# A change to a kernel

A Trainium2 kernel in raw Bass. Each change is traced through the code before it is run; then its result is given, and at the end why.

## The inputs

The reference program's inputs, by name, type and shape:

~~~text
L0_attn_x: float32 [4, 512, 256]
L0_attn_Wx: float32 [512, 256]
L0_attn_Wz: float32 [512, 256]
L0_attn_WB: float32 [8192, 256]
L0_attn_WC: float32 [8192, 256]
L0_attn_Wdt: float32 [64, 256]
L0_attn_Wlam: float32 [64, 256]
L0_attn_Wth: float32 [4096, 256]
L0_attn_A_log: float32 [64]
L0_attn_Bn_w: float32 [128]
L0_attn_Cn_w: float32 [128]
L0_attn_B_bias: float32 [64, 128]
L0_attn_C_bias: float32 [64, 128]
L0_attn_Wout: float32 [256, 512]
L0_ffn_Wr: float32 [64, 256]
L0_ffn_Wg: float32 [64, 256, 96]
L0_ffn_Wu: float32 [64, 256, 96]
L0_ffn_Wd: float32 [64, 96, 256]
~~~

## The kernel

This version passes the check below. Parts that the changes do not touch are left out, as marked.

~~~python
from contextlib import ExitStack
import numpy as np
import concourse.bass as bass
from concourse import mybir
F32 = mybir.dt.float32
F32R = mybir.dt.float32r
I32, U32 = mybir.dt.int32, mybir.dt.uint32
ALU = mybir.AluOpType
ACT = mybir.ActivationFunctionType
AX_X = mybir.AxisListType.X
P = 128
BATCH, SEQ, D = 4, 512, 256
SG = 2
KD = D // P
# ... lines 15 to 17 left out
NH2 = BATCH // SG
# ... lines 19 to 22 left out
NH, HP, NS = 64, 8, 128
NP = NH // 2
CL = 64
NC = SEQ // CL
# ... lines 27 to 38 left out
        self.sem, self.first, self.unit = ctx.enter_context(nc.semaphore(name)), 1 + ahead, unit
        every.append(self)
    def at(self, n):
        return n * self.unit + self.first
def split_matmul(e, dst, pairs, start, stop):
    n, c, ins = len(pairs) * 3, 0, None
    for (ah, al), (mh, ml) in pairs:
        for a, m in ((ah, mh), (al, mh), (ah, ml)):
            ins = e.matmul(dst, a, m, start=start and c == 0, stop=stop and c == n - 1,
# ... lines 48 to 50 left out
def build(nc, x_in, w_gu, w_down, w_router, w_att, w_x, w_z, w_dtl, w_dth, a_log, w_out, bias_in, norm_w_in,
          rank_in, ident_in, cst_in, out):
    with ExitStack() as ctx:
# ... lines 54 to 60 left out
        def sb_in(c):
            return lambda name, shape, dt=F32: c.enter_context(nc.sbuf_tensor(name, shape, dt))
# ... lines 63 to 82 left out
        before, every = sb("before", [P, P], F32R), sb("every", [P, P], F32R)
        col = sb("col", [P, 2])
        with ExitStack() as ffn_ctx:
# ... lines 86 to 92 left out
            idx = sb("idx", [P, NH2 * RT * TOPK], U32)
            w8 = sb("w8", [P, NH2 * RT, TOPK])
            owner = sb("owner", [1, NH2 * NBK], I32)
            xt = sb("xt", [P, NH2 * RT, D])
            yk = xt[:, 0:RT, :]
            rank_raw = xt[:, RT:, :].rearrange("p t d -> p (t d)")[:, 0:2 * P + 2]
            xg = [xh[:, :, :].bitcast(F32).rearrange("p k (b d) -> p (k b) d", d=D), xl[:, :, :].bitcast(F32).rearrange("p k (b d) -> p (k b) d", d=D),
                  sb("xg2", [P, 4, D])]
            slot, nth, fourth = (sb(n, [P, RT * TOPK]) for n in ("slot", "nth", "fourth"))
            wd = [sb(f"wd{i}", [NI, D]) for i in range(NWD)]
# ... lines 103 to 105 left out
            ys = [sb(f"ys{i}", [P, 4, D]) for i in range(NYS)]
            acc = [sb(f"acc{i}", [P, D]) for i in range(2)]
# ... lines 108 to 116 left out
        xd, yd = ([nc.dram_tensor(f"{n}{i}", [SLOTS, D], F32, kind="Internal").ap() for i in range(NH2)] for n in ("xd", "yd"))
        watt_dram = nc.dram_tensor("watt_dram", [NP, P, 2, ATW], F32R, kind="Internal").ap().bitcast(F32)
# ... lines 119 to 153 left out
        ones = one[:, :].to_broadcast([P, SEQ])
# ... lines 155 to 169 left out
        row_dram = nc.dram_tensor("row_dram", [NP, 2, ROWW], F32, kind="Internal").ap()
        rr_dram = [nc.dram_tensor(f"rr_dram{i}", [8, SEQ], F32, kind="Internal").ap() for i in range(2)]
        a_const, a_x = arr("a_const"), arr("a_x")
        a_wgu, a_out = arr("a_wgu"), arr("a_out")
        a_zf, a_sc = [arr(f"a_zf{i}") for i in range(NH2)], [soft(f"a_sc{i}") for i in range(NH2)]
# ... lines 175 to 199 left out
        def layernorm_pe(e, r, streams):
# ... lines 201 to 211 left out
            for r, x, xc, sq, xn, h, l, std, rstd, mb, vb in runs:
                e.wait_ge(e_rstd.sem, e_rstd.at(r + 1))
                for t in range(TT):
                    ins = e.matmul(mb[:, t * P:(t + 1) * P], rstd[:, t:t + 1].to_broadcast([P, P]), ident[:, :], start=True, stop=True)
# ... lines 216 to 253 left out
        def route_pe(e, g, h, r):
# ... lines 255 to 274 left out
            for t in range(RT - 1):
                n = RT - 1 - t
                e.matmul(rkb[:, (t + 1) * NE:].rearrange("p (t n) -> p t n", n=NE), every[:, :],
                         chosen[:, t, :].unsqueeze(1).to_broadcast([P, n, NE]), start=False, stop=t == RT - 2, skip_group_check=True)
# ... lines 279 to 290 left out
        def route_dve(e, g, h, r):
# ... lines 292 to 300 left out
            wide = lambda a: a[:, :].unsqueeze(2).to_broadcast([P, RT, NE])
            per_expert = lambda a: a[:, :].unsqueeze(1).to_broadcast([P, RT, NE])
# ... lines 303 to 323 left out
            step(e.tensor_tensor_scan(cumb[:, :], col[:, 1:2].to_broadcast([P, NE]), nblk[:, :], 0.0, ALU.mult, ALU.add))
# ... lines 325 to 353 left out
        def scatter_pool(e, g, t):
            h = g % NH2
            if t == 0:
                e.wait_ge(e_idx.sem, e_idx.at(g + 1))
                e.wait_ge(e_xt.sem, e_xt.at(4 * (g + 1)))
                e.wait_ge(a_zf[h].sem, a_zf[h].at(8))
            for k in range(TOPK):
                c = (h * RT + t) * TOPK + k
                if h == 1:
                    e.wait_ge(e_hh.sem, e_hh.at((g - 1) * NBK + (t * TOPK + k) * 7 // 4))
                e.indirect_dma_start(xd[h], bass.IndirectOffsetOnAxis(idx[:, c:c + 1], 0), xt[:, h * RT + t, :], None).then_inc(a_sc[h].sem, 16)
        def gather_pool(e, g, t):
            h = g % NH2
            if t == 0:
                for i in range(NYS):
                    e.wait_ge(a_ys[i].sem, a_ys[i].at((NBK // 4 * (g + 1) - i + NYS - 1) // NYS))
                e.wait_ge(a_sc[0].sem, a_sc[0].at(RT * TOPK * (g // NH2 + 1)))
# ... lines 371 to 374 left out
        def combine_dve(e, g, t, k):
            h, u = g % NH2, g * RT + t
            w = w8[:, h * RT + t, k:k + 1]
            e.wait_ge(a_yk[k].sem, a_yk[k].at(u + 1))
            if k == 0:
                if u >= 2:
                    e.wait_ge(e_aT.sem, e_aT.at(u - 1))
                e.tensor_scalar(acc[u % 2][:, :], yk[:, k, :], w, None, ALU.mult).then_inc(e_cm.sem, 1)
            else:
                e.wait_ge(e_cm.sem, e_cm.at(u * TOPK + k))
                e.scalar_tensor_tensor(acc[u % 2][:, :], yk[:, k, :], w, acc[u % 2][:, :], ALU.mult, ALU.add).then_inc(e_cm.sem, 1)
        def token_pe(e, g, t):
# ... lines 387 to 389 left out
            for m in range(KD):
                ins = e.transpose(aTb[:, m * P:(m + 1) * P], acc[u % 2][:, m * P:(m + 1) * P], ident[:, :])
            ins.then_inc(e_aT.sem, 1)
        def token_dve(e, g, t):
            u, s, c = g * RT + t, (g % NH2) * SG + t // TT, slice(t % TT * P, t % TT * P + P)
            e.wait_ge(e_aT.sem, e_aT.at(u + 1))
            e.tensor_tensor(xs[:, s, :, c], xs[:, s, :, c], aTb[:, 0:D].rearrange("p (m c) -> p m c", m=KD), ALU.add).then_inc(e_xo.sem, 1)
        LB = NH2 * NBK
        def blocks_pe(e, c):
# ... lines 399 to 402 left out
            def x_in_feature_rows(n):
# ... lines 404 to 408 left out
                for k in range(KD):
                    ins = e.transpose(xTb[n % 2][:, k * P:(k + 1) * P], xg[f % NXG][:, n % 4, k * P:(k + 1) * P], ident[:, :])
# ... lines 411 to 423 left out
            def down(n):
# ... lines 425 to 428 left out
                e.matmul(dnb[n % 2][:, 0:D], hT[n % 2][:, :], wd[n % NWD][:, :], start=True, stop=True).then_inc(e_dn.sem, 1)
            e.wait_ge(e_w8.sem, e_w8.at(NH2 * (c + 1)))
            e.wait_ge(e_xt.sem, e_xt.at(4 * NH2 * (c + 1)))
# ... lines 432 to 434 left out
            for n in range(LB + 2):
                if n + 1 < LB:
                    x_in_feature_rows(n + 1)
                if n < LB:
                    gate_up(n, v[n % 4])
                if 0 <= n - 1 < LB:
                    h_in_rows(n - 1)
                if n >= 2:
                    down(n - 2)
                if n % 4 == 3 and n + 1 < LB:
                    v = owners(n + 1)
                if n % 16 == 8 and n > NBK + 16:
                    token_pe(e, NH2 * c, (n - NBK) // 16 - 1)
            token_pe(e, NH2 * c, RT - 1)
        def blocks_act(e, c):
            B = c * LB
            def feature_rows(n):
                e.wait_ge(e_xgT.sem, e_xgT.at(B + n + 1))
                if B + n >= 2:
                    e.wait_ge(e_gu.sem, e_gu.at(B + n - 1))
                e.activation(xgT[n % 2][:, :, :].rearrange("p k c -> p (k c)"), xTb[n % 2][:, 0:D], ACT.Copy).then_inc(e_xe.sem, 1)
            feature_rows(0)
            for n in range(LB):
                if n + 1 < LB:
                    feature_rows(n + 1)
                e.wait_ge(e_gu.sem, e_gu.at(B + n + 1))
                if B + n >= 2:
                    e.wait_ge(e_hh.sem, e_hh.at(B + n - 1))
                e.activation(sg[n % 2][:, :], gub[n % 2][:, 0:NI], ACT.Silu).then_inc(e_sl.sem, 1)
        def blocks_dve(e, c):
            B = c * LB
            def hidden(n):
                e.wait_ge(e_sl.sem, e_sl.at(B + n + 1))
                if B + n >= 2:
                    e.wait_ge(e_hTm.sem, e_hTm.at(B + n - 1))
                e.tensor_tensor(hh[n % 2][:, :], sg[n % 2][:, :], gub[n % 2][:, NI:NI2], ALU.mult).then_inc(e_hh.sem, 1)
            def hidden_rows(n):
                e.wait_ge(e_hTm.sem, e_hTm.at(B + n + 1))
                if B + n >= 2:
                    e.wait_ge(e_dn.sem, e_dn.at(B + n - 1))
                e.tensor_copy(hT[n % 2][:, :], hTb[0:NI, 0:P]).then_inc(e_hT.sem, 1)
            def y_out(n):
                e.wait_ge(e_dn.sem, e_dn.at(B + n + 1))
                f = (B + n) // 4
                if n % 4 == 0:
                    e.wait_ge(a_ys[f % NYS].sem, a_ys[f % NYS].at(f // NYS))
                e.tensor_copy(ys[f % NYS][:, n % 4, :], dnb[n % 2][:, 0:D]).then_inc(e_ys.sem, 1)
            for n in range(LB + 2):
                if n < LB:
                    hidden(n)
                if 0 <= n - 1 < LB:
                    hidden_rows(n - 1)
                if n >= 2:
                    y_out(n - 2)
                t = (n - NBK - LATE) // 16
                if n >= NBK + LATE and n % 2 == 1 and n < LB:
                    combine_dve(e, NH2 * c, t, (n - LATE) % 16 // 2)
                if n % 16 == 10 and n > NBK + 16:
                    token_dve(e, NH2 * c, (n - NBK) // 16 - 1)
            for k in range(TOPK - LATE // 2, TOPK):
                combine_dve(e, NH2 * c, RT - 1, k)
            token_dve(e, NH2 * c, RT - 1)
        LATE = 4
        by_four = lambda a, m: a[4 * P * m:4 * P * (m + 1), :].rearrange("(p b) d -> p (b d)", b=4)
        def blocks_sp(e, c):
            B = c * LB
            def owners(n):
                e.load(sp_regs, owner[0:1, n:n + 4])
                return [e.snap(v, min_val=0, max_val=NE - 1) for v in sp_regs]
            def load_x(q):
                h, m, r = q // (NBK // 4), q % (NBK // 4), B // 4 + q
                if m == 0:
                    e.wait_ge(a_sc[h].sem, a_sc[h].at(RT * TOPK * (c + 1)))
                if r >= NXG:
                    e.wait_ge(e_xgT.sem, e_xgT.at(4 * (r - NXG + 1)))
                e.dma_start(xg[r % NXG][:, :, :].rearrange("p b d -> p (b d)"), by_four(xd[h], m)).then_inc(a_xg[r % NXG].sem, 16)
            def load_down(n, v):
                if B + n >= NWD:
                    e.wait_ge(e_dn.sem, e_dn.at(B + n - NWD + 1))
                e.dma_start(wd[n % NWD][:, :], w_down[bass.ds(v, 1), :, :].rearrange("a i d -> (a i) d")).then_inc(a_wd[n % NWD].sem, 16)
            def store_y(q):
# ... lines 516 to 522 stand in the diff
            load_down(1, v[1])
            if c == 0:
                e.wait_ge(e_w8.sem, e_w8.at(NH2))
            load_x(0)
            load_x(1)
            for n in range(LB + 4):
                if n + 2 < LB:
                    if n % 4 == 2:
                        v = owners(n + 2)
                    load_down(n + 2, v[(n + 2) % 4])
                if n % 4 == 2 and n >= 6:
# ... lines 534 to 539 stand in the diff
                        presplit_store_sp(e, q - 2)
                    if n % 16 == 6:
                        presplit_load_sp(e, q)
        def presplit_load_sp(e, q):
            for i in range(2):
                e.wait_ge(a_pst[i].sem, a_pst[i].at(q))
                e.dma_start(pw_raw[i][:, :], w_att[q + i]).then_inc(a_praw[i].sem, 16)
        def presplit_store_sp(e, q):
            for i in range(2):
                e.wait_ge(e_plo.sem, e_plo.at(q + i + 1))
                e.dma_start(watt_dram[q + i, :, 0], pw_hi[i][:, :].bitcast(F32)).then_inc(a_pst[i].sem, 16)
                e.dma_start(watt_dram[q + i, :, 1], pw_raw[i][:, :]).then_inc(a_pst[i].sem, 16)
        def presplit_pool(e, q):
            for i in range(2):
                e.wait_ge(a_praw[i].sem, a_praw[i].at(q // 2 + 1))
                e.wait_ge(a_pst[i].sem, a_pst[i].at(q))
                e.tensor_copy(pw_hi[i][:, :], pw_raw[i][:, :]).then_inc(e_phi.sem, 1)
                e.wait_ge(e_phi.sem, e_phi.at(q + i + 1))
                e.tensor_tensor(pw_raw[i][:, :].bitcast(F32R), pw_raw[i][:, :], pw_hi[i][:, :].bitcast(F32), ALU.subtract).then_inc(e_plo.sem, 1)
        def ffn_pe(e, c, r):
            with e.Fori(0, NH2) as h:
                route_pe(e, h + NH2 * c, h, h * SG + r)
            blocks_pe(e, c)
            for t in range(RT):
                token_pe(e, NH2 * c + 1, t)
        def ffn_act(e, c, r):
            with e.Fori(0, NH2) as h:
                route_act(e, h + NH2 * c, h, h * SG + r)
            blocks_act(e, c)
        def ffn_dve(e, c, r):
            with e.Fori(0, NH2) as h:
                route_dve(e, h + NH2 * c, h, h * SG + r)
            blocks_dve(e, c)
            for t in range(RT):
                for k in range(TOPK):
                    combine_dve(e, NH2 * c + 1, t, k)
                token_dve(e, NH2 * c + 1, t)
        def ffn_pool(e, c):
            for t in range(RT):
                scatter_pool(e, NH2 * c, t)
            for t in range(RT):
                scatter_pool(e, NH2 * c + 1, t)
                if c == 0:
                    presplit_pool(e, 2 * t)
            for t in range(RT):
                gather_pool(e, NH2 * c, t)
                if c == 0:
                    presplit_pool(e, NP // 2 + 2 * t)
            for t in range(RT):
                gather_pool(e, NH2 * c + 1, t)
        def ffn_sp(e, c):
# ... lines 591 to 609 stand in the diff
        a_wb, a_th = [arr(f"a_wb{i}") for i in range(2)], [arr(f"a_th{i}") for i in range(2)]
        a_aw, a_tw = arr("a_aw"), arr("a_tw")
        e_th, e_tu, e_cum = ev("e_th", 1), ev("e_tu"), ev("e_cum")
        e_rnd, e_nfr, e_afr, e_cs = ev("e_rnd"), ev("e_nfr"), ev("e_afr"), ev("e_cs")
        e_xb, e_xcc = ev("e_xb"), ev("e_xcc", 2)
        e_t, e_R, e_D, e_xw, e_xp = ev("e_t", 6), ev("e_R"), ev("e_D"), ev("e_xw"), ev("e_xp")
        e_G, e_M, e_bte, e_bt = ev("e_G"), ev("e_M", 1), ev("e_bte"), ev("e_bt", 4)
        e_S, e_sm, e_H, e_Y, e_yev = ev("e_S", 1), ev("e_sm"), ev("e_H", 2), ev("e_Y", 3), ev("e_yev")
        e_pj, e_X, e_sqs, e_ssm, e_sr = ev("e_pj", 4), ev("e_X", 2), ev("e_sqs", 2), ev("e_ssm", 2), ev("e_sr")
        e_rl, e_p1, e_p2, e_p3, e_p4, e_p5, e_pc = (ev(n) for n in "e_rl e_p1 e_p2 e_p3 e_p4 e_p5 e_pc".split())
        e_z, e_sz, e_yT, e_gt, e_o = (ev(n) for n in "e_z e_sz e_yT e_gt e_o".split())
        W = [bank[4], bank[5], bank[6], bank[7]]
        XBANK = [bank[0], bank[1]]
        SSB, YB = bank[2], bank[3]
        pair_w = lambda w, i, k: [w[:, hl, (i * KD + k) * P:(i * KD + k + 1) * P] for hl in range(2)]
        xpair = [(xh[:, k, :], xl[:, k, :]) for k in range(KD)]
        y4 = lambda a: a.rearrange("p (k h d) -> p k h d", k=NC, h=2 * UN)
        xbanks = [bank[3], W[3], W[0], W[1]]
        def prep_pe(e, b, r):
            def inner(t):
                for k in range(KD):
                    ins = e.matmul(xbanks[t][:, :], xn[:, k, t * P:(t + 1) * P], wx_sb[:, k, :], start=k == 0, stop=k == KD - 1)
                ins.then_inc(e_p2.sem, 1)
            e.wait_ge(a_aw.sem, a_aw.at(6 * (b + 1)))
            for k in range(KD):
                ins = e.matmul(W[0][0:NH, :], wdth_sb[:, k, :], xn[:, k, 0:SEQ], start=k == 0, stop=k == KD - 1)
            for s in range(2):
                for t in range(TT):
                    for k in range(KD):
                        ins = e.matmul(W[1 + s][:, t * P:(t + 1) * P], xn[:, k, t * P + s:(t + 1) * P + s], wdtl_sb[:, k, :],
                                       start=k == 0, stop=k == KD - 1)
            ins.then_inc(e_p1.sem, 1)
            e.wait_ge(e_xl.sem, e_xl.at(KD * (b + 1)))
            A_pe(e, b * NP, 0, b * (NP // 2) + 1)
            inner(0)
            inner(1)
            ss_pe(e, b * NP, 0)
            A_pe(e, b * NP + 1, 1, b * (NP // 2) + 1)
            e.wait_ge(e_pd.sem, e_pd.at(b * PREP_STEPS + 3))
            inner(2)
            inner(3)
            ss_pe(e, b * NP + 1, 1)
            e.wait_ge(e_p4.sem, e_p4.at(b + 1))
            e.nop(nofuse=True)
            for k in range(NC):
                ins = e.matmul(W[2][CL:P, k * CL:(k + 1) * CL], dect[:, k * CL:(k + 1) * CL], ident[0:NH, 0:NH],
                               start=True, stop=True)
            ins.then_inc(e_p5.sem, 1)
            A_pe(e, b * NP + 2, 2, b * (NP // 2) + 2)
        def prep_act(e, b):
            e.wait_ge(e_p1.sem, e_p1.at(b + 1))
            parts = ((sp_e[0:NH, 0, :], W[0][0:NH, :]), (tok(sp_e, 1), steps_of(0)), (tok(sp_e, 2), steps_of(1)))
            for s in range(2):
                ins = e.activation(lamk[:, s], tail_of(s), ACT.Sigmoid)
            ins.then_inc(e_p3.sem, 1)
            for o, i in parts:
                ins = e.activation(o, i, ACT.Abs)
            ins.then_inc(e_pc.sem, 1)
            A_act(e, b * NP, 0, [0])
            e.wait_ge(e_pc.sem, e_pc.at(6 * b + 1))
            e.activation(hm(sp_e), hm(sp_e), ACT.Exp, scale=-1.0)
            e.activation(tm(sp_e), tm(sp_e), ACT.Exp, scale=-1.0).then_inc(e_pc.sem, 1)
            e.activation(neg_a[:, :], neg_a[:, :], ACT.Exp).then_inc(e_pc.sem, 1)
            A_act(e, b * NP, 0, [1])
            e.wait_ge(e_pc.sem, e_pc.at(6 * b + 3))
            e.activation(neg_a[:, :], neg_a[:, :], ACT.Copy, scale=-1.0).then_inc(e_pc.sem, 1)
            e.wait_ge(e_pu.sem, e_pu.at(b + 1))
            e.activation(hm(sp_l), hm(sp_u), ACT.Ln)
            e.activation(tm(sp_l), tm(sp_u), ACT.Ln).then_inc(e_pc.sem, 1)
            A_act(e, b * NP, 0, [2, 3])
            e.wait_ge(e_pc.sem, e_pc.at(6 * b + 5))
            e.wait_ge(e_p6.sem, e_p6.at(b + 1))
            e.activation(alpha, dth, ACT.Exp, scale=neg_a[:, 0:1]).then_inc(e_pc.sem, 1)
            A_act(e, b * NP + 1, 1, [0, 1])
            A_act(e, b * NP + 1, 1, [2, 3])
            e.wait_ge(e_p5.sem, e_p5.at(b + 1))
            src = W[2][CL:P, :].rearrange("p (k a q) -> p k q a", k=NC, a=2)
            e.activation(decay_t[CL:P, :, :, :], src, ACT.Copy).then_inc(e_p3.sem, 1)
        PREP_STEPS = 10
        e_pd, e_pu, e_p6 = ev("e_pd"), ev("e_pu"), ev("e_p6")
# ... lines 690 to 694 left out
        def prep_dve(e, b):
# ... lines 696 to 730 left out
            e.tensor_copy(end_rows[:, :, 1:NC], ends.unsqueeze(1).to_broadcast([NH, 32, NC - 1])).then_inc(e_p4.sem, 1)
# ... lines 732 to 738 left out
            wide = lambda a, t: a[:, t, :].unsqueeze(2).to_broadcast([P, NH, HP])
            for t in range(TT):
                e.wait_ge(e_p2.sem, e_p2.at(TT * b + t + 1))
                src = xbanks[t][:, :].rearrange("p (n d) -> p n d", n=NH)
                e.tensor_tensor(x1[:, :, t, :], src, wide(coef, t), ALU.mult)
                ins = e.tensor_tensor(x2[:, :, t, :], src, wide(gam, t), ALU.mult)
# ... lines 745 to 749 left out
        def attn_load_sp(e, b):
# ... lines 751 to 753 left out
            for dst, src in ((wx_sb, w_x), (wdtl_sb, w_dtl), (wdth_sb, w_dth),
                             (bias, bias_in), (norm_w, norm_w_in), (neg_a, a_log)):
                e.dma_start(dst[:], src).then_inc(a_aw.sem, 16)
# ... lines 757 to 761 left out
        def prep_sp(e, b):
            e.wait_ge(e_p4.sem, e_p4.at(b + 1))
            e.nop(nofuse=True)
            for a in range(2):
# ... lines 766 to 768 left out
                for kp in range(2):
                    dst = row_dram[:, kp, SEQ + a * (SEQ // 2):SEQ + (a + 1) * (SEQ // 2)]
                    s4 = hrow[r, SEQ:2 * SEQ].rearrange("p (t k c) -> p t k c", t=TT, k=2)
                    e.dma_start(dst.rearrange("q (t c) -> q t c", t=TT), s4[:, :, kp, :]).then_inc(a_roww.sem, 16)
# ... lines 773 to 778 left out
        def row_sp(e, dst, q, cols, sem):
            for a in range(2):
                src = row_dram[q] if isinstance(q, int) else row_dram[bass.ds(q, 1)].rearrange("a r w -> (a r) w")
                half = slice(CL * a, CL * a + CL)
                e.dma_start(dst[half, :], src[a:a + 1, cols].to_broadcast([CL, cols.stop - cols.start])).then_inc(sem, 16)
# ... lines 784 to 817 left out
        def A_pe(e, m, j, cnt, parts=range(4)):
            if parts[0] == 0:
                e.wait_ge(a_wb[j % 2].sem, a_wb[j % 2].at(cnt))
            for i in parts:
# ... lines 822 to 835 left out
        def A_act(e, m, j, parts=range(4)):
            if parts[0] == 0:
                e.wait_ge(e_t.sem, e_t.at(2 * (m - 3)))
            for i in parts:
# ... lines 840 to 860 left out
        def R_sp(e, gm, par, cnt):
# ... lines 862 to 873 left out
            for a in range(2):
                src = rr_dram[par].rearrange("(g a) t -> a g t", a=2)[a:a + 1]
                e.dma_start(rr_bc[par][CL * a:CL * a + CL, :, :], src.to_broadcast([CL, 4, SEQ])).then_inc(a_rr[par].sem, 16)
        def F_dve1(e, n, j, cnt):
# ... lines 878 to 881 left out
            for ty, dst in ((0, e_xb), (1, e_xcc)):
                r = rr_bc[par][:, (j % 2) * 2 + ty, :]
                both = xbc[j][:, 2 * ty:2 * ty + 2, :]
                e.tensor_tensor(both, both, r.unsqueeze(1).to_broadcast([P, 2, SEQ]), ALU.mult).then_inc(dst.sem, 1)
        def F_dve2(e, n, j, cnt):
# ... lines 887 to 893 left out
            dend = dk.rearrange("p (c w) -> p c w", w=CL)[:, :, CL - 1:CL].to_broadcast([P, 2 * TT, PW])
            e.scalar_tensor_tensor(xwp[p2][:, :].rearrange("p (c w) -> p c w", w=PW), dend, constant("last_row"),
                                             x1p[j][:, :].rearrange("p (c w) -> p c w", w=PW), ALU.add, ALU.mult).then_inc(e_xw.sem, 1)
        def F_dve3(e, n, j, q, types):
# ... lines 898 to 903 left out
            for ty in types:
                bias_of = lambda i: bias[:, bass.ds(q, 1) if not isinstance(q, int) else slice(q, q + 1), i:i + 1].rearrange("p a c -> p (a c)")
                for o, i in ((R, 2 * ty), (tmp, 2 * ty + 1)):
                    ins = e.scalar_tensor_tensor(o[:, 2 * ty:2 * ty + 2, :], X[:, i, :].unsqueeze(1).to_broadcast([P, 2, SEQ]),
# ... lines 908 to 917 left out
        def XP_act(e, n, j, q):
            e.wait_ge(e_Y.sem, e_Y.at(n - 3))
            for dst, src in ((x1p, x1), (x2p, x2)):
                v = src[:, bass.ds(2 * q, 2) if not isinstance(q, int) else slice(2 * q, 2 * q + 2), :, :]
                for k in range(2):
                    o = dst[j % 4][:, :].rearrange("p (c k d) -> p c k d", c=2 * TT, k=2)[:, :, k, :]
# ... lines 924 to 926 left out
        def K1_pe(e, p, j, with_F, with_T):
# ... lines 928 to 931 left out
            for a in range(2):
                dst, h = W[3 if a == 0 else 0], slice(CL * a, CL * a + CL)
                for k in range(NC):
                    o = dst[CL * (k % 2):CL * (k % 2) + CL, CL * (k // 2):CL * (k // 2) + CL]
# ... lines 936 to 1002 left out
        def Y_dve(e, p, q4, n, nfr_done):
# ... lines 1004 to 1008 left out
            dec = dec.rearrange("p k q a -> p k (q a)").unsqueeze(3).to_broadcast([CL, NC, 2 * UN, HP])
# ... lines 1010 to 1117 left out
        def turn_sp(e, b, it, first, last):
            N, Q, NB = b * NP + it * UN, it * UN, NP // UN
            for j in range(UN):
# ... lines 1121 to 1130 left out
                if not (last and j >= 1):
                    e.wait_ge(e_th.sem, e_th.at(n + 2))
                    e.nop(nofuse=True)
                    src = watt_dram[q + 3] if isinstance(q, int) else watt_dram[bass.ds(q + 3, 1)].rearrange("a p h w -> (a p) h w")
                    e.dma_start(th[(j + 1) % 2][:, :, :].bitcast(F32), src[:, :, BCW:]).then_inc(a_th[(j + 1) % 2].sem, 16)
                if not last:
                    e.wait_ge(e_pj.sem, e_pj.at(4 * (n + 3)))
                    e.nop(nofuse=True)
                    src = watt_dram[q + 4] if isinstance(q, int) else watt_dram[bass.ds(q + 4, 1)].rearrange("a p h w -> (a p) h w")
                    e.dma_start(wb[j % 2][:, :, :].bitcast(F32), src[:, :, 0:BCW]).then_inc(a_wb[j % 2].sem, 16)
# ... lines 1141 to 1227 left out
            e.wait_ge(e_sz.sem, e_sz.at(KI * (b + 1)))
            e.wait_ge(e_yev.sem, e_yev.at((b + 1) * (NP // UN)))
            for f in range(KI):
                for t in range(TT):
                    ins = e.transpose(bank[f][:, t * P:(t + 1) * P], ysb[:, t, f * P:(f + 1) * P], ident[:, :])
                ins.then_inc(e_yT.sem, 1)
            e.wait_ge(e_gt.sem, e_gt.at(KI * (b + 1)))
            for m in range(KD):
                for f in range(KI):
                    ins = e.matmul(bank[4 + m][:, :], wo_sb[:, f, m * P:(m + 1) * P], gated[:, f, :], start=f == 0, stop=f == KI - 1)
                ins.then_inc(e_o.sem, 1)
        def tail_dve(e, b, s):
            e.wait_ge(e_Y.sem, e_Y.at((b + 1) * NP))
            for f in range(KI):
                e.wait_ge(e_sz.sem, e_sz.at(KI * b + f + 1))
                e.wait_ge(e_yT.sem, e_yT.at(KI * b + f + 1))
                e.tensor_tensor(gated[:, f, :], silu_z[f], bank[f][:, :], ALU.mult).then_inc(e_gt.sem, 1)
            for m in range(KD):
                e.wait_ge(e_o.sem, e_o.at(KD * b + m + 1))
                e.tensor_tensor(stream(s)(m), stream(s)(m), bank[4 + m][:, :], ALU.add)
        NCONST = 4
        LNF = NH2 * SG
        seq_of = lambda a, n: a[n:n + 1, :, :, :].rearrange("a p k t -> (a p) k t")
        block = ctx.enter_context(nc.Block())
        def start_signals(e, n):
            for v in signals[n::5]:
                if v.first:
                    e.sem_inc(v.sem, v.first)
        @block.tensor
        def _(e):
            start_signals(e, 0)
            pe_regs.extend(e.alloc_register(f"pe_owner{i}") for i in range(4))
            e.wait_ge(a_const.sem, a_const.at(NCONST))
            e.wait_ge(e_init.sem, e_init.at(3))
            e.wait_ge(a_x.sem, a_x.at(BATCH))
            ffn_pe(e, 0, 0)
            end_phase(e, 0)
            with e.Fori(0, BATCH) as b:
                layernorm_pe(e, b + LNF, [stream(b)])
                e.wait_ge(e_xn.sem, e_xn.at(KD * (b + LNF + 1)))
                prep_pe(e, b, b + LNF)
                pairs_pe(e, b)
                tail_pe(e, b)
                end_phase(e, b + 1)
            ffn_pe(e, 1, LNF + BATCH)
            end_phase(e, BATCH + 1)
        @block.scalar
        def _(e):
            start_signals(e, 1)
            e.wait_ge(a_const.sem, a_const.at(NCONST))
            e.activation(before[:, :], rank_raw[:, 0:P], ACT.Copy)
            e.activation(every[:, :], rank_raw[:, P:2 * P], ACT.Copy)
            e.activation(col[:, :], rank_raw[:, 2 * P:], ACT.Copy).then_inc(e_init.sem, 1)
            e.wait_ge(e_init.sem, e_init.at(3))
            ffn_act(e, 0, 0)
            end_phase(e, 0)
            with e.Fori(0, BATCH) as b:
                layernorm_act(e, b + LNF, [stream(b)], b)
                prep_act(e, b)
                pairs_act(e, b)
                end_phase(e, b + 1)
            ffn_act(e, 1, LNF + BATCH)
            end_phase(e, BATCH + 1)
        @block.gpsimd
        def _(e):
            start_signals(e, 2)
            e.memset(mean_w[:, :], 1.0 / D)
            e.memset(xn[:, :, SEQ:], 0.0)
            e.memset(eps_nm[:, :], EPS_NORM)
            e.memset(magic[:, :], MAGIC)
            e.memset(half_pi[:, :], float(np.pi / 2))
            e.memset(eps_ln[:, :], EPS_LN).then_inc(e_init.sem, 1)
            ffn_pool(e, 0)
            end_phase(e, 0)
            with e.Fori(0, BATCH) as b:
                pairs_pool(e, b)
                end_phase(e, b + 1)
            ffn_pool(e, 1)
            end_phase(e, BATCH + 1)
        @block.vector
# ... lines 1308 to 1313 stand in the diff
            end_phase(e, 0)
            with e.Fori(0, BATCH) as b:
                layernorm_dve(e, b + LNF, [stream(b)], b)
                e.wait_ge(a_aw.sem, a_aw.at(6 * (b + 1)))
                prep_dve(e, b)
                pairs_dve(e, b)
                tail_dve(e, b, b)
                end_phase(e, b + 1)
            ffn_dve(e, 1, LNF + BATCH)
            end_phase(e, BATCH + 1)
        @block.sync
        def _(e):
            start_signals(e, 4)
            sp_regs.extend(e.alloc_register(f"sp_owner{i}") for i in range(4))
            e.dma_start(rank_raw[:, :], rank_in).then_inc(a_const.sem, 16)
            e.dma_start(ident[:, :], ident_in).then_inc(a_const.sem, 16)
            e.dma_start(wr_sb[:, :, :], w_router).then_inc(a_const.sem, 16)
            e.dma_start(cst[:, :], cst_in).then_inc(a_const.sem, 16)
# ... lines 1332 to 1338 stand in the diff
                attn_load_sp(e, b)
                early_sp(e, b)
                prep_sp(e, b)
                pairs_sp(e, b)
                end_phase(e, b + 1)
            ffn_sp(e, 1)
            for s in range(BATCH):
                e.wait_ge(e_xo.sem, e_xo.at(NH2 * RT + (s // SG * SG + SG) * TT))
                e.dma_start(seq_of(out, s), xs[:, s]).then_inc(a_out.sem, 16)
            e.wait_ge(a_out.sem, a_out.at(BATCH))
            end_phase(e, BATCH + 1)
def feature_major(w):
    return np.ascontiguousarray(w.reshape(-1, P, w.shape[1]).transpose(1, 0, 2))
def arrays_of(a):
    x = a["L0_attn_x"].transpose(0, 2, 1).reshape(BATCH, KD, P, SEQ).transpose(0, 2, 1, 3)
    gate_up = np.concatenate([a["L0_ffn_Wg"], a["L0_ffn_Wu"]], axis=2)
    p = np.arange(P)
    rank = np.concatenate([p[:, None] < p[None], np.ones((P, P)), p[:, None], np.ones((P, 1))], axis=1).astype(np.float32)
    def tiles(w, eo):
        w = w.reshape(NP, 2, -1, eo, D).transpose(0, 3, 4, 1, 2).reshape(NP, eo, KD, P, P)
        return w.transpose(0, 3, 1, 2, 4)
    bc = np.concatenate([tiles(a["L0_attn_WB"], 2), tiles(a["L0_attn_WC"], 2)], axis=2).reshape(NP, P, BCW)
    th = tiles(a["L0_attn_Wth"], 1).reshape(NP, P, THW)
    per_row = lambda v: v.reshape(NP, 2, NS // 2, 2).transpose(1, 2, 0, 3).reshape(P, NP, 2)
    bias = np.concatenate([per_row(a["L0_attn_B_bias"]), per_row(a["L0_attn_C_bias"])], axis=2)
    nw = np.concatenate([np.tile(a[w].reshape(NS // 2, 2), (2, 1)) for w in ("L0_attn_Bn_w", "L0_attn_Cn_w")], axis=1)
    by_parity = lambda v: v.reshape(NP, 2, -1).transpose(1, 0, 2).reshape(NH, -1)
    t = np.arange(SEQ) % CL
    shift = (t[None] == p[:, None] % CL + 1).astype(np.float32)
    diag = (t[None] == p[:, None] % CL).astype(np.float32)
    last = (p % CL == CL - 1).astype(np.float32)[:, None]
    head = (p[:, None, None, None, None] // CL == np.arange(2)[None, None, :, None, None]) * np.ones((P, 2, 2, HP, NC - 1))
    chunk = (p[:, None, None, None] // CL == np.arange(2)[None, None, :, None]) * np.ones((P, 2 * TT, 2, HP))
    one_hot = np.zeros((P, P + 6))
    one_hot[p, 6 + p // CL] = 1.0
    cst = np.concatenate([v.reshape(P, -1) for v in (shift, diag, last, head, chunk, one_hot)], axis=1)
    arrays = {
        "x_in": x,
        "w_gu": gate_up.reshape(NE, KD, P, NI2).transpose(2, 0, 1, 3),
        "w_down": a["L0_ffn_Wd"],
        "w_router": feature_major(a["L0_ffn_Wr"].T),
        "w_att": np.concatenate([bc, th], axis=2),
        "w_x": feature_major(a["L0_attn_Wx"].T),
        "w_z": feature_major(a["L0_attn_Wz"].T),
        "w_dtl": feature_major(np.concatenate([a["L0_attn_Wdt"], a["L0_attn_Wlam"]]).T),
        "w_dth": feature_major(by_parity(a["L0_attn_Wdt"]).T),
        "a_log": by_parity(a["L0_attn_A_log"]),
        "w_out": feature_major(a["L0_attn_Wout"].T),
        "bias_in": bias,
        "norm_w_in": nw,
        "rank_in": rank,
        "ident_in": np.eye(P, dtype=np.float32),
        "cst_in": cst.astype(np.float32),
    }
    return {k: np.ascontiguousarray(v) for k, v in arrays.items()}
def kernel(**inputs):
    import concourse.bacc as bacc
    from concourse.bass_utils import run_bass_kernel_spmd
    arrays = arrays_of({k: np.asarray(v) for k, v in inputs.items()})
    nc = bacc.Bacc("TRN2", target_bir_lowering=False, num_devices=1)
    args = [nc.dram_tensor(n, v.shape, mybir.dt.from_np(v.dtype), kind="ExternalInput").ap() for n, v in arrays.items()]
    out = nc.dram_tensor("out_x", (BATCH, P, KD, SEQ), F32, kind="ExternalOutput").ap()
    build(nc, *args, out)
    r = run_bass_kernel_spmd(nc, [arrays], core_ids=[0])
    got = r.results[0]["out_x"]
    return np.ascontiguousarray(got.transpose(0, 3, 2, 1).reshape(BATCH, SEQ, D))
~~~

## The check

Each version is built for the chip and then run in the instruction-level simulator with its race detector on. The run must end, and the outputs must be finite and agree with the reference within bounds. A version can fail by a data race, a semaphore race, a deadlock, NaN or inf, wrong values, a read of memory that it has not written, or a refusal by the build. The simulator fills memory that was never written with NaN and refuses most reads of bytes that still belong to an earlier tile.

## Change 1, to the kernel above

~~~diff
--- before.py
+++ after.py
@@ -516,7 +516,6 @@
                 h, m, r = q // (NBK // 4), q % (NBK // 4), B // 4 + q
                 e.wait_ge(e_ys.sem, e_ys.at(4 * (r + 1)))
                 e.dma_start(by_four(yd[h], m), ys[r % NYS][:, :, :].rearrange("p b d -> p (b d)")).then_inc(a_ys[r % NYS].sem, 16)
-            e.wait_ge(a_zf[1].sem, a_zf[1].at(8))
             e.wait_ge(e_owner.sem, e_owner.at(NH2 * (c + 1)))
             v = owners(0)
             load_down(0, v[0])
@@ -534,6 +533,8 @@
                     store_y(n // 4 - 1)
                 if n % 4 == 0 and n + 8 < LB:
                     load_x(n // 4 + 2)
+                if c == 0 and n % 4 == 1 and n < 32:
+                    zero_fill_sp(e, 1, acc[0][:, :], [n // 4])
                 if c == 0 and n < LB:
                     q = n // 16 * 2
                     if n % 16 == 2 and q > 0:
@@ -591,19 +592,18 @@
             for i in range(4):
                 n = slice(i * NE // 4, (i + 1) * NE // 4)
                 e.dma_start(wgu[:, n], w_gu[:, n]).then_inc(a_wgu.sem, 16)
-            if c == 0:
-                zero_fill_sp(e, 1, 1)
             blocks_sp(e, c)
             if c == 0:
                 presplit_store_sp(e, NP - 2)
                 for i in range(2):
                     e.wait_ge(a_pst[i].sem, a_pst[i].at(NP))
-        def zero_fill_sp(e, h, w):
+        def zero_fill_sp(e, h, zeros, parts):
             n = SLOTS // P // 8
-            for i in range(8):
+            w = zeros.shape[1]
+            for i in parts:
                 dst = xd[h].rearrange("(p b) d -> p (b d)", p=P)[:, i * n * D:(i + 1) * n * D]
-                src = xg[2][:, 0:w, :].rearrange("p a d -> p (a d)").unsqueeze(1).to_broadcast([P, n // w, w * D])
-                e.dma_start(dst.rearrange("p (b d) -> p b d", d=w * D), src).then_inc(a_zf[h].sem, 16)
+                src = zeros.unsqueeze(1).to_broadcast([P, n * D // w, w])
+                e.dma_start(dst.rearrange("p (b d) -> p b d", d=w), src).then_inc(a_zf[h].sem, 16)
         a_r1, a_r2, a_roww = arr("a_r1"), arr("a_r2"), arr("a_roww")
         a_rr = [arr(f"a_rr{i}") for i in range(2)]
         a_dt, a_al, a_end = [arr(f"a_dt{i}") for i in range(2)], [arr(f"a_al{i}") for i in range(2)], [arr(f"a_end{i}") for i in range(4)]
@@ -1308,6 +1308,7 @@
         def _(e):
             start_signals(e, 3)
             e.memset(xg[2][:, :, :], 0.0)
+            e.memset(acc[0][:, :], 0.0)
             e.memset(top[:, :, :], 0.0).then_inc(e_init.sem, 1)
             e.wait_ge(e_init.sem, e_init.at(3))
             ffn_dve(e, 0, 0)
@@ -1332,7 +1333,7 @@
             for s in range(BATCH):
                 e.dma_start(xs[:, s], seq_of(x_in, s)).then_inc(a_x.sem, 16)
             e.wait_ge(e_init.sem, e_init.at(3))
-            zero_fill_sp(e, 0, 4)
+            zero_fill_sp(e, 0, xg[2][:, :, :].rearrange("p a d -> p (a d)"), range(8))
             ffn_sp(e, 0)
             end_phase(e, 0)
             with e.Fori(0, BATCH) as b:
~~~

### Trace

**Step 1. The hunks in order.**
- Hunk 1 removes from SP the wait `e.wait_ge(a_zf[1].sem, a_zf[1].at(8))` that stood ahead of `owners(0)` in `blocks_sp`.
- Hunk 2 adds inside SP's `n` loop, for `c == 0`, `n % 4 == 1` and `n < 32`, one part of the fill of `xd[1]` from `acc[0]`, with part number `n // 4`.
- Hunk 3 removes the up-front `zero_fill_sp(e, 1, 1)` from `ffn_sp`. It also rewrites `zero_fill_sp` to take a source and a list of parts; `a_zf[h]` still rises once per part.
- Hunk 4 adds a VectorE memset of `acc[0]` between the memsets of `xg[2]` and `top`.
- Hunk 5 makes the call for `xd[0]` pass all of `xg[2]` as a 2-D view, with `range(8)`.

**Step 2. Shapes.** The presplit loop runs q = n // 16 * 2 while n < LB, and the closing `presplit_store_sp(e, NP - 2)` uses NP = 32. With q reaching 30, LB is 256, so NBK = 128. SLOTS is left out; NBK blocks of 128 rows would give 16384. Then `n = SLOTS // P // 8` is 16 rows per partition and part. For `acc[0]`, w = 256 and the broadcast is [P, 16, 256]. For `xg[2]`, w = 1024 and it is [P, 4, 1024]. Both match the destination's 4096 elements per partition, and a DMA source may repeat. The operands are legal.

**Step 3. Who writes the zeros of `acc[0]` before SP reads them?** The memset on VectorE precedes `e.memset(top[:, :, :], 0.0).then_inc(e_init.sem, 1)`. The Trainium skill describes VectorE's queue as strict FIFO, with a pipeline drain between operations, so the increment on the later memset follows the earlier one. SP passes `e.wait_ge(e_init.sem, e_init.at(3))` before either fill. The bytes are written before the first read.

**Step 4. Does `combine_dve` overwrite `acc[0]` while a fill still reads it?** Its first write is at u = 0, k = 0, after `e.wait_ge(a_yk[k].sem, a_yk[k].at(u + 1))`. The gathers behind that wait are issued by Pool after `scatter_pool(e, NH2 * c + 1, t)`, whose t = 0 call waits for `a_zf[1].at(8)`. All eight reads would be finished by then, so that overwrite is ordered.

**Step 5. What did the removed SP wait protect?** It kept `load_x(2)`, which writes `xg[2]` at n = 0 with no `e_xgT` wait because r = 2 is below NXG = 3, away from fills still reading `xg[2]`. Now only the fill of `xd[0]` reads `xg[2]`. SP's `load_x(0)` waits for `a_sc[0].at(RT * TOPK * (c + 1))`, and Pool issued those scatters only after `a_zf[0].at(8)`. The reads of `xg[2]` end before `load_x(2)`. No race opens there.

**Step 6. Does anyone now wait for fills that SP has not issued?** Pool's order in `ffn_pool(e, 0)` is all of `scatter_pool(e, 0, t)`, then for t = 0 `scatter_pool(e, 1, 0)` followed by `presplit_pool(e, 0)`. In `scatter_pool(e, 1, 0)` h is 1 and t is 0, so the line `e.wait_ge(a_zf[h].sem, a_zf[h].at(8))` holds Pool until eight parts have landed. `at(n)` is `n * self.unit + self.first`, and `start_signals` adds only `first`. Eight real completions are therefore needed.

**Step 7. SP's loop by hand, c = 0.**
- n = 0: `load_x(2)`.
- n = 1: part 0.
- n = 5: part 1.
- n = 6: q = 0, and `presplit_load_sp(e, 0)` waits for `a_pst[i].at(0)`, which the start value meets.
- n = 9: part 2.
- n = 13: part 3.
- n = 17: part 4.
- n = 18: q = 18 // 16 * 2 = 2, with n % 16 == 2 and q > 0, so `presplit_store_sp(e, 0)` is called.

Parts 5, 6 and 7 belong to n = 21, 25 and 29. After n = 17 at most five completions can be on `a_zf[1]`.

**Step 8. Can SP get past n = 18?** `presplit_store_sp(e, 0)` begins, for i = 0, with `e.wait_ge(e_plo.sem, e_plo.at(q + i + 1))`, which is `e_plo.at(1)`. The only printed increment of `e_plo` is the `tensor_tensor` in `presplit_pool`. Its first call on Pool is `presplit_pool(e, 0)`, placed after `scatter_pool(e, 1, 0)`. Pool stands at `a_zf[1].at(8)` with at most five parts counted, and the missing three are behind SP's own wait. SP waits for Pool and Pool waits for SP.

**Step 9. Is there another way out of the cycle?** The start value of `e_plo` is `at(0)`, below `at(1)` by one unit. The declaration's `ahead` is left out but enters both the start value and the target, so it cancels. No other printed line fills `xd[1]` or increments `a_zf[1]`; hunk 3 removed the call that issued all eight early. Both waits are unconditional for c = 0, and 18 < LB.

Before the change, all eight parts were issued ahead of `blocks_sp`, so Pool could pass. Its further waits in scatter t = 0 go only up to k = 7, `e_hh.at(7 * 7 // 4)`, which is block count 12 and reachable before n = 18. The old schedule was consistent; the new one moves three parts beyond the store.

**Step 10. Does a different fault come earlier?** SP reaches n = 18 by the ordinary flow: the blocks need only the group 0 scatters, which depend on `a_zf[0]`, and that is filled completely before `ffn_sp`. Reads of `xd[1]` by `load_x` start at q = 32, far beyond n = 18, so no half-filled data is consumed. The other engines run a few more blocks and then starve on `a_wd`.

**Step 11. Weighing.** The operands, the memset and both reuses of the zero sources close. The moved fill leaves a two-engine cycle that holds on every schedule: SP at n = 18 on `e_plo.at(1)`, Pool on `a_zf[1].at(8)` with five of eight parts issued. The forecast is that the simulated run stops with these engines waiting on each other.

Verdict before the run: it deadlocks (chance of passing: 3 in 100).

### Result

The version deadlocked.

~~~text
DeadlockException: Deadlock detected!
simulate(): machine quiescent with 6 timeline(s) still parked — deadlock:
  Core 0: SP waits for PL, PL waits for SP.
  The program has branches, so an instruction said to be still to come may never run.
  Core 0: SP is stuck at I-31187 (DMACopy, kernel.py:551): e_plo (Sem166) is 1 and must be >= 2. PL I-21727 (TensorTensor, kernel.py:559) would add 1, but comes 20 instructions after I-21691, where PL is stuck; 31 more instructions would add to it.
  Core 0: PL is stuck at I-21691 (EventSemaphore, just before kernel.py:364): a_zf1 (Sem105) is 81 and must be >= 129. SP I-31212 (DMACopy, kernel.py:606) would add 16, but comes 11 instructions after I-31187, where SP is stuck; 2 more instructions would add to it.
  Core 0: PE is stuck at I-894 (EventSemaphore, just before kernel.py:429): a_wd1 (Sem112) is 81 and must be >= 97. SP I-31197 (DMACopy, kernel.py:514) would add 16, but comes 5 instructions after I-31187, where SP is stuck; 122 more instructions would add to it.
  Core 0: ACT is stuck at I-17451 (EventSemaphore, just before kernel.py:455): e_xgT (Sem150) is 26 and must be >= 27. PE I-907 (Matmult, kernel.py:410) would add 1, but comes 5 instructions after I-894, where PE is stuck; 486 more instructions would add to it.
  Core 0: DVE is stuck at I-24389 (TensorCopy, kernel.py:481): e_dn (Sem157) is 22 and must be >= 23. PE I-895 (Matmult, kernel.py:429) would add 1, but comes 1 instruction after I-894, where PE is stuck; 490 more instructions would add to it.
~~~

## Trying a fix

Steps 6 to 8 found it: PL needs `a_zf1` at 129 but has 81, five parts; SP at `presplit_store_sp` needs `e_plo` at 2 but has 1. All eight parts must be issued before n = 18. Odd n below 16 supplies that and keeps the fill spread.

~~~diff
--- before.py
+++ after.py
@@ -534,6 +534,6 @@
                 if n % 4 == 0 and n + 8 < LB:
                     load_x(n // 4 + 2)
-                if c == 0 and n % 4 == 1 and n < 32:
-                    zero_fill_sp(e, 1, acc[0][:, :], [n // 4])
+                if c == 0 and n % 2 == 1 and n < 16:
+                    zero_fill_sp(e, 1, acc[0][:, :], [n // 2])
                 if c == 0 and n < LB:
                     q = n // 16 * 2
~~~

Parts 0 to 7 now go out at n = 1, 3, ..., 15, so `a_zf1` can reach 129 without SP passing n = 18. Pool then needs at most 12 hidden blocks before its first presplit, and their loads are already issued. The zeros in `acc[0]` stay intact until Pool's gathers. A hidden race over `acc[0]` or `xg[2]` remains possible, but both reuses are ordered through Pool's waits, so a pass is likely. Chance of passing: 91 in 100.

The patched version passed the check.

The pass confirms that issuing the eight parts at odd n up to 15 ends the cycle; the patched version was not run on a chip. The patch cures the fault without a new wait. It gives up part of the spread: the last part moves from n = 29 to n = 15. "All eight parts must be issued before n = 18" is a little too strict: they must be issued before the store at n = 18, and the fill stands ahead of that store in the loop body. Even that holds only while Pool's order stays: calling `presplit_pool(e, 2 * t)` ahead of the group 1 scatter is another place to mend.

## Why change 1 failed

The rule comes from the code and the message: a wait whose remaining increments lie behind a wait that it must itself release never ends. In the passing kernel `zero_fill_sp(e, 1, 1)` issued the whole fill before `blocks_sp`, so Pool could always pass. The Trainium skill's page "Debugging Trainium Hangs" lists unsatisfiable waits as a cause of hangs, so a chip would hang too (not run).

The trace in hindsight. Steps 6 to 8 decided it, and the message confirms their counts.

One reason is weaker than it reads. Step 3 says "with a pipeline drain between operations, so the increment on the later memset follows the earlier one"; the Trainium skill's page "VectorE: DVE Perf Modes" says that the drain is not a fence for data visibility. The conclusion of step 3 still holds in the simulator: the patched version keeps the same memsets and the same `e_init` wait, and it passed the check with the race detector on.

Step 2 inferred LB = 256 and guessed SLOTS. `LB = NH2 * NBK` is printed, but NBK and SLOTS are defined in left-out lines; the deadlock needs only LB above 18. Step 9's cancelling `ahead` is borne out: `e_plo` rests one unit below its target.

The failing run stops before `combine_dve` reuses `acc[0]`, so it says nothing of step 4. The patched version keeps both reuses of steps 4 and 5 and passed, which agrees with those steps.

To carry over. When an up-front batch of DMAs is spread over a later loop on the same queue, list every wait that now stands ahead of its last part, and check that none needs, directly or through other engines, an increment that an engine makes only after its wait for the full batch.
